# Two transformer layers with attention and routed mixture-of-experts feed-forward blocks

A Trainium2 kernel in raw Bass, and a series of changes to it. Each change is traced through the code, then its result is given.

The kernel keeps all 64 token tiles in `X` and runs two layers over 16 batches, each layer adding an attention result and the result of one of eight experts per token. `steps` pipelines the batches: every engine runs its own loop, buffers come in two halves chosen by parity, and a `Count` starts at `HEAD` batches' worth so that waits on batches before the first are already met. DVE normalizes and routes, Pool scales the rows and scatters them by indirect DMA into `sorted_x`, SP, PE, ACT and DVE run the experts slot tile by slot tile into `sorted_y`, and Pool gathers the rows back for `combine`. Semaphore waits order the engines against each other and against the DMAs. Within one engine, waits on its own counts and drains order an instruction after the one whose result it reads.

## The inputs

The reference program's inputs, by name, type and shape:

~~~text
L0_attn_x: float32 [16, 512, 128]
L0_attn_Wq: float32 [128, 128]
L0_attn_bq: float32 [128]
L0_attn_Wk: float32 [128, 128]
L0_attn_bk: float32 [128]
L0_attn_Wv: float32 [128, 128]
L0_attn_bv: float32 [128]
L0_attn_Wo: float32 [128, 128]
L0_attn_bo: float32 [128]
L0_attn_R: float32 [8, 8]
L0_ffn_rms_w: float32 [128]
L0_ffn_gate_w: float32 [8, 128]
L0_ffn_W1: float32 [8, 128, 512]
L0_ffn_b1: float32 [8, 512]
L0_ffn_W2: float32 [8, 512, 128]
L0_ffn_b2: float32 [8, 128]
L1_attn_W_DQ: float32 [64, 8]
L1_attn_W_UQ: float32 [8, 64]
L1_attn_W_DKV: float32 [128, 8]
L1_attn_W_UKV: float32 [16, 128]
L1_attn_W_QR: float32 [64, 8]
L1_attn_W_KR: float32 [64, 8]
L1_attn_W_O: float32 [8, 8]
L1_attn_q_norm_w: float32 [8]
L1_attn_k_norm_w: float32 [8]
L1_ffn_centroids: float32 [8, 128]
L1_ffn_w1: float32 [8, 128, 512]
L1_ffn_b1: float32 [8, 512]
L1_ffn_w2: float32 [8, 512, 128]
L1_ffn_b2: float32 [8, 128]
L1_ffn_gamma: float32 [8, 128]
L1_ffn_beta: float32 [8, 128]
~~~

## The kernel

This version passes the check below. Parts that the changes do not touch are left out, as marked.

~~~python
from contextlib import ExitStack
import numpy as np
import concourse.bass as bass
from concourse import mybir
F32 = mybir.dt.float32
BF16 = mybir.dt.bfloat16
I32 = mybir.dt.int32
ALU = mybir.AluOpType
ACT = mybir.ActivationFunctionType
AX_X = mybir.AxisListType.X
P = 128
D = 128
SEQ = 512
BATCHES = 16
TPB = SEQ // P
TILES = BATCHES * TPB
HEADS = 16
HD = D // HEADS
PAIRS = HEADS // 2
QUADS = HEADS // 4
E = 8
F = 512
FC = F // P
SLOT_TILES = TILES + E
HEAD = 2
X_LOADS = 4
LOW = -1e30
PARTS = [(0, 0), (1, 0), (2, 0), (0, 1), (1, 1), (0, 2)]
K_STACK = len(PARTS) * HD
K_FULL = K_STACK + 3
ARENA = 17200
LN_EPS = 1e-5
RMS_EPS0 = 1e-6
RMS_EPS1 = 1.1920929e-07
FFN_EPS1 = 1e-5
class Count:
    def __init__(self, handle, per):
        self.handle, self.per = handle, per
    def at(self, k, c):
        return k * self.per + (self.per * HEAD + c)
    def start(self, eng):
        eng.sem_inc(self.handle, self.per * HEAD)
def steps(eng, items, depth, body):
    begin = depth + depth % 2
    turns = (items - begin) // 2
    flags = lambda t: [0 <= t - s < items for s in range(depth + 1)]
    for t in range(begin):
        body(t, t % 2, t // 2, flags(t))
    if turns == 1:
        for u in range(2):
            body(begin + u, u, begin // 2, flags(begin + u))
    elif turns > 1:
        with eng.Fori(0, turns) as turn:
            for u in range(2):
                body(turn * 2 + (begin + u), u, turn + begin // 2, [True] * (depth + 1))
    for t in range(begin + 2 * turns, items + depth):
        body(t, t % 2, t // 2, flags(t))
def build(nc, x, Wq, bq, Wk, bk, Wv, bv, Wo, bo, R, rms_w, gate_w, W1, b1, W2, b2,
# ... lines 59 to 61 left out
    with ctx:
        def sb(name, shape, dt=F32):
            return ctx.enter_context(nc.sbuf_tensor(name, shape, dt))
        def sem(name):
            return ctx.enter_context(nc.semaphore(name))
        def count(name, per=1):
            return Count(sem(name), per)
        bank = [ctx.enter_context(nc.psum_tensor(f"bank{i}", [P, 512], F32)) for i in range(8)]
        sorted_x = nc.dram_tensor("sorted_x", (SLOT_TILES * P, D), F32, kind="Internal").ap()
        sorted_y = nc.dram_tensor("sorted_y", (SLOT_TILES * P, D), F32, kind="Internal").ap()
        parts_d = [nc.dram_tensor(f"parts_d{u}", (P, 6, SEQ), BF16, kind="Internal").ap() for u in range(2)]
        mrow_d = [nc.dram_tensor(f"mrow_d{h}", (24, SEQ), BF16, kind="Internal").ap() for h in range(2)]
        X = sb("X", [P, TILES, D])
# ... lines 75 to 105 left out
        PROJ = sb("PROJ", [P, 4 * P])
        nrm8 = sb("nrm8", [HD, 2])
        kwbc = sb("kwbc", [P, HD])
        MV = sb("MV", [P, TILES, 2])
        RS = sb("RS", [P, TILES])
        R2 = sb("R2", [P, TILES])
        tmp64 = sb("tmp64", [P, 4, TILES])
        LG = sb("LG", [P, TILES, E])
# ... lines 114 to 119 left out
        EID = sb("EID", [P, SLOT_TILES], I32)
        POS = sb("POS", [P, TILES], I32)
        SC = sb("SC", [P, TILES])
# ... lines 123 to 131 left out
        def carve(n, dt=F32):
            a = at_[0]
            at_[0] += n
            assert at_[0] <= ARENA, at_[0]
            v = arena[:, a:a + n]
            return v if dt == F32 else v.bitcast(dt)
# ... lines 138 to 141 left out
        qs = carve(TPB * HEADS); qr = carve(TPB * HEADS)
        kvm = carve(P); kvo = carve(P); ot = carve(SEQ)
        at_[0] = 0
        xin = [carve(P) for _ in range(2)]
# ... lines 146 to 154 left out
        ms = carve(P); rq = carve(P); rt1 = carve(P); rln = carve(P)
        qn = carve(SEQ); kn = carve(SEQ)
        r1 = carve(2 * SEQ).rearrange("p (a n) -> p a n", a=2)
        parts = carve(6 * SEQ // 2, BF16).rearrange("p (a n) -> p a n", a=6)
        qst = [carve(PAIRS * SEQ // 2, BF16).rearrange("p (a n) -> p a n", a=PAIRS) for _ in range(2)]
        kst = [carve(PAIRS * SEQ // 2, BF16).rearrange("p (a n) -> p a n", a=PAIRS) for _ in range(2)]
        mrowT = [carve(SEQ // 2, BF16) for _ in range(2)]
        MX = carve(HEADS * TPB)
        mr = carve(3 * 32)
        att = carve(SEQ)
        OTs = carve(SEQ)
        rden = carve(HEADS)
        mparts = carve(2 * 3 * 8 * TPB // 2, BF16)
        vaug = sb("vaug", [P, 2, TPB * HEADS * 32])
        junk = sb("junk", [P, 2, SEQ], BF16)
        s_x = [sem(f"x_loaded{i}") for i in range(X_LOADS)]
        s_w = sem("weights_loaded")
        s_wf0 = sem("ffn0_weights_loaded")
        s_wf1 = sem("ffn1_weights_loaded")
        s_zd = sem("sorted_x_zeroed")
        s_cst = sem("constants_ready")
        s_set_pe = sem("setup_pe")
        s_set_dv = sem("setup_dve")
        s_stat = sem("stats_step")
        s_sq = sem("sqrt_done")
        s_rt_dv = sem("routing_dve")
        s_rt_pe = sem("routing_pe")
        s_rt_ac = sem("routing_act")
        s_route = sem("routed")
        s_out = sem("out_stored")
        cB = [{n: count(f"{n}_l{l}") for n in ("b_xs", "b_T", "b_xT", "b_lg", "b_lgc")} for l in range(2)]
        cC = {n: count(n) for n in ("c_xs", "c_T", "c_xT", "c_qkv", "c_v", "c_qk", "c_proj", "c_exp", "c_kv",
                                    "c_kvm", "c_qz", "c_qzT", "c_qzTc", "c_kvo", "c_kvoc", "c_o", "c_x",
                                    "c_xr")}
        s_scat = [[sem(f"scattered_l{l}_{u}") for u in range(2)] for l in range(2)]
        cD = [{n: count(f"{n}_l{l}") for n in ("d_T", "d_xT", "d_h", "d_hs", "d_hT", "d_hb", "d_ha", "d_y",
                                               "d_ys")} for l in range(2)]
        s_xin = [[sem(f"slots_in_l{l}_{u}") for u in range(2)] for l in range(2)]
        s_yout = [[sem(f"slots_out_l{l}_{u}") for u in range(2)] for l in range(2)]
        s_gat = [[sem(f"gathered_l{l}_{u}") for u in range(2)] for l in range(2)]
        cG = [count(f"combined_l{l}") for l in range(2)]
        c_idx = [count(f"indices_l{l}") for l in range(2)]
        s_f1 = sem("ffn1_weights_folded")
        cF = {n: count(n, per) for n, per in (
            ("f_xs", 1), ("f_xadd", 1), ("f_xr", 1), ("f_A", 7), ("f_Ae", 5), ("f_va", 1), ("f_sq", 1), ("f_ms", 1),
            ("f_ln", 1), ("f_p1", 2), ("f_qn", 1), ("f_kn", 1), ("f_kn0", 1), ("f_kw", 1), ("f_r1", 2), ("f_p2", 1), ("f_p3", 1),
            ("f_S", 64), ("f_mx", 64), ("f_ST", 64), ("f_P", 64), ("f_PV", 64), ("f_O", 4), ("f_OT", 4),
            ("f_att", 4), ("f_fin", 1), ("f_mp", 2), ("f_mT", 2), ("f_mTc", 2))}
        s_parts = [sem(f"parts_written{u}") for u in range(2)]
        s_stack = [[sem(f"stack_loaded{u}{h}") for h in range(2)] for u in range(2)]
        s_mrw = [sem(f"mrow_written{h}") for h in range(2)]
        s_mrl = [sem(f"mrow_loaded{h}") for h in range(2)]
        s_one = sem("ones_in_stacks")
        counts_by_engine = {
            "pe": [c[n] for c in cB for n in ("b_T", "b_lg")] + [cC[n] for n in ("c_T", "c_qkv", "c_proj", "c_kv",
                  "c_qzT", "c_kvo", "c_o")] + [c[n] for c in cD for n in ("d_T", "d_h", "d_hT", "d_y")]
                  + [cF[n] for n in ("f_A", "f_S", "f_ST", "f_PV", "f_OT", "f_mT")],
            "dve": [c[n] for c in cB for n in ("b_xs", "b_lgc")] + [cC[n] for n in ("c_xs", "c_v", "c_kvm", "c_qz",
                   "c_qzTc", "c_kvoc", "c_x")] + [c[n] for c in cD for n in ("d_hb", "d_ys")] + cG
                   + [cF[n] for n in ("f_xs", "f_ms", "f_qn", "f_kn0", "f_r1", "f_mx", "f_att", "f_mp")],
            "act": [c["b_xT"] for c in cB] + [cC[n] for n in ("c_xT", "c_qk", "c_exp")]
                   + [c[n] for c in cD for n in ("d_xT", "d_hs", "d_ha")]
                   + [cF[n] for n in ("f_Ae", "f_ln", "f_p1", "f_p2", "f_P", "f_O", "f_mTc")],
            "pool": [cC["c_xr"]] + c_idx + [cF[n] for n in ("f_xadd", "f_xr", "f_va", "f_sq", "f_kn", "f_kw", "f_p3", "f_fin")],
        }
        tiles_of = lambda k: bass.ds(k * TPB, TPB)
        v3 = lambda ap, n: ap.rearrange("p (t c) -> p t c", t=n)
        N_W = 16 * 25
        block = ctx.enter_context(nc.Block())
        @block.sync
        def _(sp):
            small = [
                (wn[:, 0, :], Wq), (wn[:, 1, :], Wk), (wn[:, 2, :], Wv), (wn[:, 3, :], Wo),
                (vecs[:, 0:1], bq.unsqueeze(1)), (vecs[:, 1:2], bk.unsqueeze(1)), (vecs[:, 2:3], rms_w.unsqueeze(1)),
                (bvo[:, 0, :], bv.partition_broadcast(P)), (bvo[:, 1, :], bo.partition_broadcast(P)),
                (Rn[:, :], R), (gln[:, 0, :], gate_w), (gln[:, 1, :], centroids),
                (gb[0:E, :], gamma), (gb[E:2 * E, :], beta),
                (wsm[0:64, 0, 0:HD], W_DQ), (wsm[0:HD, 1, 0:64], W_UQ), (wsm[:, 2, 0:HD], W_DKV),
                (wsm[0:2 * HD, 3, :], W_UKV), (wsm[0:HD, 5, :], W_UKV[HD:2 * HD, :]),
                (wsm[0:64, 0, HD:2 * HD], W_QR), (wsm[0:64, 0, 2 * HD:3 * HD], W_KR), (wsm[0:HD, 4, 0:HD], W_O),
                (nrm8[:, 0:1], q_norm_w.unsqueeze(1)), (kwbc[:, :], k_norm_w.partition_broadcast(P)),
                (b1L[0][:, :], b1.rearrange("e (c f) -> (e c) f", c=FC)),
            ]
            assert 16 * len(small) == N_W
            xt = x.rearrange("b (t p) d -> p (b t) d", p=P)
            n_x = TILES // X_LOADS
            def load_x(i):
                sp.dma_start(X[:, i * n_x:(i + 1) * n_x, :], xt[:, i * n_x:(i + 1) * n_x, :]).then_inc(s_x[i], 16)
            load_x(0)
            for dst, src in small:
                sp.dma_start(dst, src).then_inc(s_w, 16)
            for i in range(1, X_LOADS):
                load_x(i)
            sp.wait_ge(s_cst, 1)
            zt = sorted_x.rearrange("(n p) d -> n p d", p=P)
            for n in range(SLOT_TILES // TPB):
                sp.dma_start(zt[n * TPB:(n + 1) * TPB].rearrange("t p d -> p t d"),
                             zeros512[:, :].rearrange("p (t d) -> p t d", t=TPB)).then_inc(s_zd, 16)
            for e in range(0, E, 2):
                sp.dma_start(W1s[:, e * F:(e + 2) * F].rearrange("p (e f) -> p e f", e=2),
                             W1[e:e + 2].rearrange("e d f -> d e f")).then_inc(s_wf0, 16)
                sp.dma_start(W2s[:, e * F:(e + 2) * F].rearrange("p (ec d) -> p ec d", ec=2 * FC),
                             W2[e:e + 2].rearrange("e (c p) d -> p (e c) d", p=P)).then_inc(s_wf0, 16)
            sp.dma_start(b2bc[:, :].rearrange("p (e d) -> p e d", e=E), b2.partition_broadcast(P)).then_inc(s_wf0, 16)
            def expert_io(l):
                for u in range(2):
                    sp.wait_ge(s_scat[l][u], 64 * (BATCHES // 2))
                def step(t, u, half, active):
                    if active[0]:
                        sp.wait_ge(cD[l]["d_T"].handle, cD[l]["d_T"].at(t - 2, 1))
                        sp.dma_start(xin[u], sorted_x[bass.ds(t * P, P), :]).then_inc(s_xin[l][u], 16)
                    if active[3]:
                        w = (u + 1) % 2
                        sp.wait_ge(cD[l]["d_ys"].handle, cD[l]["d_ys"].at(t - 3, 1))
                        sp.dma_start(sorted_y[bass.ds((t - 3) * P, P), :], ys[w]).then_inc(s_yout[l][w], 16)
                steps(sp, SLOT_TILES, 3, step)
            sp.wait_ge(cC["c_x"].handle, cC["c_x"].at(BATCHES - 1, 1))
            expert_io(0)
            sp.wait_ge(cD[0]["d_y"].handle, cD[0]["d_y"].at(SLOT_TILES - 1, 1))
# ... lines 274 to 282 left out
            def attention_io(t, u, half, active):
                b, w = t - 1, (u + 1) % 2
                if active[0]:
                    sp.wait_ge(cF["f_p2"].handle, cF["f_p2"].at(t, 1))
                    sp.wait_ge(cF["f_p3"].handle, cF["f_p3"].at(t, 1))
                    for h in range(2):
                        sp.wait_ge(s_stack[u][h], half * (24 * 16))
# ... lines 290 to 321 left out
            steps(sp, BATCHES, 2, attention_io)
            sp.wait_ge(cF["f_fin"].handle, cF["f_fin"].at(BATCHES - 1, 1))
            expert_io(1)
            od = out.rearrange("b (t p) d -> p (b t) d", p=P)
            def store(t, u, half, active):
                sp.wait_ge(cG[1].handle, cG[1].at(t, 1))
                sp.dma_start(od[:, tiles_of(t), :], X[:, tiles_of(t), :]).then_inc(s_out, 16)
            steps(sp, BATCHES, 0, store)
            sp.wait_ge(s_out, 16 * BATCHES)
        @block.gpsimd
        def _(pool):
            for c in counts_by_engine["pool"]:
                c.start(pool)
            g = nc.gpsimd
            g.memset(zeros512[:, :], 0.0).then_inc(s_cst, 1)
            g.memset(ident[:, :], 0.0)
            g.memset(ones512[:, :], 1.0)
# ... lines 339 to 352 left out
            g.affine_select(out=maskT[:, :], in_=rt[:, 0, 0:P], compare_op=ALU.is_ge, fill=LOW, base=0,
                            pattern=[[1, P]], channel_multiplier=-1)
            g.affine_select(out=maskS[:, SEQ - P:], in_=maskS[:, SEQ - P:], compare_op=ALU.is_ge, fill=LOW, base=0,
                            pattern=[[-1, P]], channel_multiplier=1)
            bv3 = blk[:, :].rearrange("p (h d) -> p h d", h=HEADS)
            g.affine_select(out=bv3, in_=bv3, compare_op=ALU.is_ge, fill=0.0, base=0,
                            pattern=[[-HD, HEADS], [0, HD]], channel_multiplier=1)
            pool.drain()
            g.affine_select(out=bv3, in_=bv3, compare_op=ALU.is_ge, fill=0.0, base=HD - 1,
                            pattern=[[HD, HEADS], [0, HD]], channel_multiplier=-1)
            for u in range(2):
                one_col = vaug[:, u, :].rearrange("p (th c) -> p th c", c=32)[:, :, HD:HD + 1]
                g.memset(one_col, 1.0)
            pool.drain()
            g.tensor_copy(identb[:, :], ident[:, :]).then_inc(s_cst, 1)
            def scatter(l, k, u, half):
                pool.nop(nofuse=True)
                for t in range(TPB):
                    g.indirect_dma_start(sorted_x[:, :], bass.IndirectOffsetOnAxis(ap=idx[:, u, t:t + 1], axis=0),
                                         xr[:, u, t * D:(t + 1) * D], None).then_inc(s_scat[l][u], 16)
            def scaled_rows(k, u):
                g.tensor_tensor(v3(xr[:, u, :], TPB), v3(xs[:, u, :], TPB),
                                R2[:, tiles_of(k)].unsqueeze(2).to_broadcast([P, TPB, D]), ALU.mult)
                return g.tensor_copy(idx[:, u, :], POS[:, tiles_of(k)])
            pool.wait_ge(s_route, 1)
            pool.wait_ge(s_zd, 16 * (SLOT_TILES // TPB))
            def layer0(t, u, half, active):
                pool.wait_ge(cC["c_xs"].handle, cC["c_xs"].at(t, 1))
                pool.wait_ge(s_scat[0][u], half * 64)
                scaled_rows(t, u).then_inc(cC["c_xr"].handle, 1)
                pool.wait_ge(cC["c_xr"].handle, cC["c_xr"].at(t, 1))
                scatter(0, t, u, half)
            steps(pool, BATCHES, 0, layer0)
            def gather(l):
                for u in range(2):
                    pool.wait_ge(s_yout[l][u], 16 * (SLOT_TILES // 2))
                    pool.wait_ge(s_scat[l][u], 64 * (BATCHES // 2))
                def step(t, u, half, active):
                    pool.wait_ge(cG[l].handle, cG[l].at(t - 2, 1))
                    pool.wait_ge(s_gat[l][u], half * 64)
                    pool.nop(nofuse=True)
                    g.tensor_copy(idx[:, u, :], POS[:, tiles_of(t)]).then_inc(c_idx[l].handle, 1)
                    pool.wait_ge(c_idx[l].handle, c_idx[l].at(t, 1))
                    pool.nop(nofuse=True)
                    for j in range(TPB):
                        g.indirect_dma_start(yg[:, u, j * D:(j + 1) * D], None, sorted_y[:, :],
                                             bass.IndirectOffsetOnAxis(ap=idx[:, u, j:j + 1], axis=0)) \
                            .then_inc(s_gat[l][u], 16)
                steps(pool, BATCHES, 0, step)
            gather(0)
            pool.wait_ge(cG[0].handle, cG[0].at(BATCHES - 1, 1))
            for u in range(2):
                g.memset(kst[u], 1.0)
                ins = g.memset(qst[u], 0.0)
            ins.then_inc(s_one, 1)
            pool.wait_ge(s_route, 2)
            for u in range(2):
                pool.wait_ge(s_gat[0][u], 64 * (BATCHES // 2))
            def layer1(t, u, half, active):
                if active[1]:
                    w = (u + 1) % 2
                    pool.wait_ge(cF["f_Ae"].handle, cF["f_Ae"].at(t - 1, 5))
                    pool.wait_ge(cF["f_PV"].handle, cF["f_PV"].at(t - 3, 64))
                    pool.nop(nofuse=True)
                    g.tensor_copy(vaug[:, w, :].rearrange("p (th r) -> p th r", r=32)[:, :, 0:HD],
                                  vst.rearrange("p t (h d) -> p (t h) d", d=HD)).then_inc(cF["f_va"].handle, 1)
                if active[0]:
                    pool.wait_ge(cF["f_xs"].handle, cF["f_xs"].at(t, 1))
                    pool.wait_ge(s_scat[1][u], half * 64)
                    scaled_rows(t, u).then_inc(cF["f_xr"].handle, 1)
                    g.tensor_tensor(X[:, tiles_of(t), :], X[:, tiles_of(t), :], v3(xs[:, u, :], TPB),
                                    ALU.add).then_inc(cF["f_xadd"].handle, 1)
                    pool.wait_ge(cF["f_xr"].handle, cF["f_xr"].at(t, 1))
                    scatter(1, t, u, half)
                    pool.wait_ge(cF["f_Ae"].handle, cF["f_Ae"].at(t, 5))
                    pool.wait_ge(cF["f_ms"].handle, cF["f_ms"].at(t - 1, 1))
                    qk = raw[:, :, 0:256]
                    g.tensor_tensor(v3(sq, TPB), qk, qk, ALU.mult).then_inc(cF["f_sq"].handle, 1)
                    pool.wait_ge(cF["f_kn0"].handle, cF["f_kn0"].at(t, 1))
                    k3 = kn.rearrange("p (n d) -> p n d", d=HD)
                    g.tensor_tensor(k3, k3, kwbc[:, :].unsqueeze(1).to_broadcast([P, SEQ // HD, HD]),
                                    ALU.mult).then_inc(cF["f_kw"].handle, 1)
                    pool.wait_ge(cF["f_kw"].handle, cF["f_kw"].at(t, 1))
                    g.tensor_tensor(v3(kn, TPB), v3(kn, TPB), raw[:, :, 256:384], ALU.add) \
                        .then_inc(cF["f_kn"].handle, 1)
                    pool.wait_ge(cF["f_p2"].handle, cF["f_p2"].at(t, 1))
                    for a in range(2):
                        ins = g.tensor_tensor(parts[:, 3 * a + 2, :], r1[:, a, :], parts[:, 3 * a + 1, :],
                                              ALU.subtract)
                    ins.then_inc(cF["f_p3"].handle, 1)
                if active[2]:
                    pool.wait_ge(cF["f_att"].handle, cF["f_att"].at(t - 2, 4))
                    g.tensor_tensor(X[:, tiles_of(t - 2), :], X[:, tiles_of(t - 2), :], v3(att, TPB), ALU.add) \
                        .then_inc(cF["f_fin"].handle, 1)
            steps(pool, BATCHES, 2, layer1)
            gather(1)
        @block.vector
        def _(dve):
# ... lines 451 to 453 left out
            def tt(out, a, b, op):
                return v.tensor_tensor(out, a, b, op)
            dve.wait_ge(s_cst, 2)
            dve.wait_ge(s_w, N_W)
            v.tensor_scalar(sqblk[:, :], blk[:, :], -0.5 / HD, None, ALU.mult).then_inc(s_set_dv, 1)
# ... lines 459 to 486 left out
            ins.then_inc(s_set_dv, 1)
            def stats_of_batch(k):
                for t in range(TPB):
                    v.bn_stats(st6[:, t, :], X[:, k * TPB + t, :])
                dve.drain()
                for t in range(TPB):
                    v.bn_aggr(mv4[:, t, :], st6[:, t, :])
                dve.drain()
                return v.tensor_copy(MV[:, tiles_of(k), :], mv4[:, :, :])
# ... lines 496 to 511 left out
            def norms(eps2):
                dve.drain()
                v.tensor_scalar(tmp64[:, 3, :], MV[:, :, 1], LN_EPS, None, ALU.add)
                rsqrt64(RS[:, :], tmp64[:, 3, :])
                tt(tmp64[:, 3, :], RS[:, :], RS[:, :], ALU.mult)
                dve.drain()
                tt(tmp64[:, 3, :], tmp64[:, 3, :], MV[:, :, 1], ALU.mult)
                dve.drain()
                v.tensor_scalar(tmp64[:, 3, :], tmp64[:, 3, :], eps2, None, ALU.add)
                rsqrt64(R2[:, :], tmp64[:, 3, :])
# ... lines 522 to 527 left out
            def logits(l):
                c = cB[l]
                def step(t, u, half, active):
                    if active[0]:
                        dve.wait_ge(c["b_T"].handle, c["b_T"].at(t - 2, 1))
                        normalize(t, u).then_inc(c["b_xs"].handle, 1)
                    if active[1]:
                        w = (u + 1) % 2
                        dve.wait_ge(c["b_lg"].handle, c["b_lg"].at(t - 1, 1))
                        v.tensor_copy(LG[:, tiles_of(t - 1), :],
                                      v3(bank[2 + w][:, 0:TPB * E], TPB)).then_inc(c["b_lgc"].handle, 1)
                steps(dve, BATCHES, 1, step)
            n_pe = [0]
            def route(l):
# ... lines 542 to 597 left out
                tt(rs8[:, 5, :], rs8[:, 4, :], rs8[:, 3, :], ALU.subtract)
                tt(rj[:, :, :], iotaJ[:, :].unsqueeze(2).to_broadcast([P, SLOT_TILES, E]),
                   rs8[:, 4, :].unsqueeze(1).to_broadcast([P, SLOT_TILES, E]), ALU.is_ge)
                dve.drain()
                v.tensor_reduce(rjs[:, :], rj[:, :, :], AX_X, ALU.add)
# ... lines 603 to 607 left out
                v.tensor_copy(EID[:, :], rjs[:, :])
                e3 = lambda i: rt[:, i, :].rearrange("p (e t) -> p e t", e=E)
                tt(e3(2), e3(2), rs8[:, 7, :].unsqueeze(2).to_broadcast([P, E, TILES]), ALU.add)
                dve.drain()
                tt(e3(2), e3(2), ohE[:, :, :], ALU.mult)
                dve.drain()
                v.tensor_reduce(tmp64[:, 0, :], rt[:, 2, :].rearrange("p (e t) -> p t e", e=E), AX_X, ALU.add)
                dve.drain()
                v.tensor_copy(POS[:, :], tmp64[:, 0, :]).then_inc(s_route, 1)
            for i in range(X_LOADS):
                dve.wait_ge(s_x[i], 16)
                first = i * (BATCHES // X_LOADS)
                steps(dve, BATCHES // X_LOADS, 0, lambda t, u, half, active, first=first: stats_of_batch(t + first))
            norms(RMS_EPS0)
            logits(0)
            route(0)
            dve.wait_ge(s_wf0, 16 * 9)
            v.tensor_scalar(W1s[:, :], W1s[:, :], vecs[:, 2:3], None, ALU.mult)
            def attention0(t, u, half, active):
                c = cC
                w = (u + 1) % 2
                if active[0]:
                    dve.wait_ge(c["c_T"].handle, c["c_T"].at(t - 2, 1))
                    dve.wait_ge(c["c_xr"].handle, c["c_xr"].at(t - 2, 1))
                    normalize(t, u).then_inc(c["c_xs"].handle, 1)
                if active[1]:
                    dve.wait_ge(c["c_qkv"].handle, c["c_qkv"].at(t - 1, 1))
                    dve.wait_ge(c["c_kv"].handle, c["c_kv"].at(t - 3 + 0, 1))
                    tt(v3(v_s[w], TPB), v3(bank[3][:, :], TPB),
                       bvo[:, 0, :].unsqueeze(1).to_broadcast([P, TPB, D]), ALU.add).then_inc(c["c_v"].handle, 1)
                if active[2]:
                    k = t - 2
# ... lines 640 to 648 left out
                    tt(qz.rearrange("p (n d) -> p n d", d=HD), q3,
                       qr.unsqueeze(2).to_broadcast([P, TPB * HEADS, HD]), ALU.mult).then_inc(c["c_qz"].handle, 1)
                    dve.wait_ge(c["c_kv"].handle, c["c_kv"].at(k, 1))
                    tt(kvm, bank[7][:, 0:P], blk[:, :], ALU.mult).then_inc(c["c_kvm"].handle, 1)
# ... lines 653 to 665 left out
                def step(t, u, half, active):
                    if active[1]:
                        k, w = t - 1, (u + 1) % 2
                        dve.wait_ge(c["d_hT"].handle, c["d_hT"].at(k, 1))
                        dve.wait_ge(c["d_ha"].handle, c["d_ha"].at(k - 2, 1))
                        e = dve.value_load(EID[0:1, bass.ds(k, 1)], min_val=0, max_val=E - 1)
                        tt(v3(hb[w], FC), v3(bank[3 + w][:, :], FC),
                           b1T[:, bass.ds(e * FC, FC)].unsqueeze(2).to_broadcast([P, FC, P]), ALU.add) \
                            .then_inc(c["d_hb"].handle, 1)
                    if active[2]:
                        k, w = t - 2, u
                        dve.wait_ge(c["d_y"].handle, c["d_y"].at(k, 1))
                        dve.wait_ge(s_yout[l][w], (half - 1) * 16)
                        e = dve.value_load(EID[0:1, bass.ds(k, 1)], min_val=0, max_val=E - 1)
                        tt(ys[w], bank[5 + w][:, 0:D], b2bc[:, bass.ds(e * D, D)], ALU.add) \
                            .then_inc(c["d_ys"].handle, 1)
                steps(dve, SLOT_TILES, 2, step)
            def combine(l, with_stats):
                def step(t, u, half, active):
                    dve.wait_ge(s_gat[l][u], half * 64 + 64)
                    if l == 1:
                        dve.wait_ge(cF["f_fin"].handle, cF["f_fin"].at(t, 1))
                    for j in range(TPB):
                        ins = v.scalar_tensor_tensor(out=X[:, t * TPB + j, :], in0=yg[:, u, j * D:(j + 1) * D],
                                                     scalar=SC[:, bass.ds(t * TPB + j, 1)], op0=ALU.mult,
                                                     in1=X[:, t * TPB + j, :], op1=ALU.add)
                    ins.then_inc(cG[l].handle, 1)
                    if with_stats:
                        dve.drain()
                        stats_of_batch(t)
                steps(dve, BATCHES, 0, step)
            experts(0)
            combine(0, True)
            norms(FFN_EPS1)
            logits(1)
# ... lines 701 to 711 left out
            def attention1(t, u, half, active):
                c = cF
                a, b, k = t, t - 1, t - 2
                w = (u + 1) % 2
                def at(name, i, n):
                    dve.wait_ge(c[name].handle, c[name].at(i, n))
                def maximum(n):
                    h, qt = s_items[n]
                    width = (qt + 1) * P
                    at("f_S", b, n + 1)
                    at("f_mx", b, n - 1)
                    dve.nop(nofuse=True)
                    v.tensor_tensor_reduce(out=junk[:, n % 2, 0:width], in0=bank[n % 2][:, 0:width],
                                           in1=maskS[:, SEQ - width:], scale=1.0, scalar=3 * LOW,
                                           op0=ALU.add, op1=ALU.max, accum_out=MX[:, qt * HEADS + h:qt * HEADS + h + 1]) \
                        .then_inc(c["f_mx"].handle, 1)
                def max_parts(h):
                    m3 = MX.rearrange("p (q h) -> p q h", q=TPB)[:, :, 8 * h:8 * h + 8]
                    r = [mr[:, 32 * i:32 * i + 32].rearrange("p (q h) -> p q h", q=TPB) for i in range(3)]
                    mp = mparts[:, 96 * h:96 * h + 96].rearrange("p (q s h) -> p q s h", q=TPB, s=3)
                    dve.drain()
                    v.tensor_scalar(r[0], m3, -1.0, None, ALU.mult)
# ... lines 734 to 742 left out
                def prepare(n):
                    if n == 0:
                        at("f_A", a - 2, 1)
                        at("f_xadd", a - 2, 1)
                        normalize(a, u).then_inc(c["f_xs"].handle, 1)
                    if n == 20:
                        at("f_sq", a, 1)
                        v.tensor_reduce(ms, sq.rearrange("p (n d) -> p n d", d=HD), AX_X, ALU.add)
                        dve.drain()
                        v.tensor_scalar(ms, ms, 1.0 / HD, RMS_EPS1, ALU.mult, ALU.add).then_inc(c["f_ms"].handle, 1)
                    if n == 26:
# ... lines 754 to 764 left out
                        for i, dst in ((1, kn), (0, qn)):
                            src = raw[:, :, 128 * i:128 * i + 128].rearrange("p t (h d) -> p t h d", d=HD)
                            ins = tt(dst.rearrange("p (t h d) -> p t h d", t=TPB, d=HD), src,
                                     r4[:, i].unsqueeze(3).to_broadcast([P, TPB, HEADS, HD]), ALU.mult)
                            ins.then_inc(c["f_kn0" if i else "f_qn"].handle, 1)
                    if n in (40, 46):
                        i = 0 if n == 40 else 1
# ... lines 772 to 774 left out
                        if i == 0:
                            v.scalar_tensor_tensor(out=r1[:, 0, :], in0=src, scalar=vecs[:, 3:4], op0=ALU.mult,
                                                   in1=parts[:, 0, :], op1=ALU.subtract).then_inc(c["f_r1"].handle, 1)
                        else:
                            tt(r1[:, 1, :], src, parts[:, 3, :], ALU.subtract).then_inc(c["f_r1"].handle, 1)
                def normalized_output(qd):
                    at("f_OT", k, qd + 1)
# ... lines 782 to 786 left out
                    tt(att.rearrange("p (t g j d) -> p t g j d", t=TPB, g=QUADS, d=HD)[:, :, qd],
                       o4[:, :, :, 0:HD], rden.rearrange("p (t j) -> p t j", t=TPB).unsqueeze(3)
                       .to_broadcast([P, TPB, 4, HD]), ALU.mult).then_inc(c["f_att"].handle, 1)
                for n in range(64):
                    if active[0]:
# ... lines 792 to 806 left out
        def _(act):
# ... lines 808 to 810 left out
            def root(n):
                act.wait_ge(s_stat, n)
                s.activation(tmp64[:, 1, :], tmp64[:, 0, :], ACT.Sqrt).then_inc(s_sq, 1)
            def transposed(l):
                c = cB[l]
                def step(t, u, half, active):
                    act.wait_ge(c["b_T"].handle, c["b_T"].at(t, 1))
                    act.wait_ge(c["b_lg"].handle, c["b_lg"].at(t - 2, 1))
                    s.copy(xT[:, u, :], bank[u][:, :]).then_inc(c["b_xT"].handle, 1)
                steps(act, BATCHES, 0, step)
# ... lines 821 to 847 left out
                def step(t, u, half, active):
                    if active[0]:
                        act.wait_ge(c["d_T"].handle, c["d_T"].at(t, 1))
                        act.wait_ge(c["d_h"].handle, c["d_h"].at(t - 2, 1))
                        s.copy(xinT[u], bank[0][:, u * P:u * P + P]).then_inc(c["d_xT"].handle, 1)
                        act.wait_ge(c["d_h"].handle, c["d_h"].at(t, 1))
                        act.wait_ge(c["d_hT"].handle, c["d_hT"].at(t - 2, 1))
                        s.copy(hs[u], bank[1 + u][:, :]).then_inc(c["d_hs"].handle, 1)
                    if active[1]:
                        k, w = t - 1, (u + 1) % 2
                        act.wait_ge(c["d_hb"].handle, c["d_hb"].at(k, 1))
                        act.wait_ge(c["d_y"].handle, c["d_y"].at(k - 2, 1))
                        s.activation(ha[w], hb[w], func).then_inc(c["d_ha"].handle, 1)
# ... lines 861 to 866 left out
            s.activation(tmp64[:, 2, :], tmp64[:, 2, :], ACT.Exp, scale=-1.0).then_inc(s_rt_ac, 1)
            act.wait_ge(s_route, 2)
            def attention1(t, u, half, active):
                c = cF
                a, b, k = t, t - 1, t - 2
                def at(name, i, n):
                    act.wait_ge(c[name].handle, c[name].at(i, n))
                def prepare(n):
# ... lines 875 to 887 left out
                    if n == 23:
                        at("f_ms", a, 1)
                        s.activation(rln, ms, ACT.Ln)
                        act.drain()
                        s.activation(rq, rln, ACT.Exp, scale=-0.5).then_inc(c["f_ln"].handle, 1)
                    if n in (39, 45):
                        i = 0 if n == 39 else 1
                        at("f_A", a, 6 + i)
                        if i == 0:
                            act.wait_ge(s_parts[(u + 1) % 2], (half + u) * 16)
                            s.activation(parts[:, 0, :], bank[6][:, :], ACT.Identity, scale=vecs[:, 3:4]) \
                                .then_inc(cF["f_p1"].handle, 1)
                        else:
                            s.copy(parts[:, 3, :], bank[6][:, :]).then_inc(cF["f_p1"].handle, 1)
                    if n == 50:
                        at("f_r1", a, 2)
                        s.copy(parts[:, 1, :], r1[:, 0, :])
                        s.copy(parts[:, 4, :], r1[:, 1, :]).then_inc(c["f_p2"].handle, 1)
                def max_rows(h):
                    at("f_mT", b, h + 1)
                    act.wait_ge(s_mrw[h], b * 16)
                    s.copy(mrowT[h][0:24, :], bank[7][:, 0:256].bitcast(BF16)[0:24, :]) \
                        .then_inc(c["f_mTc"].handle, 1)
# ... lines 911 to 927 left out
            def evacuate_output(act, at, k, qd):
                at("f_PV", k, 16 * qd + 16)
                at("f_OT", k, qd)
                s.copy(OTs, bank[4 + qd % 2][:, :]).then_inc(cF["f_O"].handle, 1)
# ... lines 932 to 934 left out
        def _(pe):
            for c in counts_by_engine["pe"]:
                c.start(pe)
            mm = nc.tensor.matmul
            def product(out, lhsT, rhs, start=True, stop=True, skip=False):
                return mm(out, lhsT, rhs, start=start, stop=stop, skip_group_check=skip)
            def transpose(out, in_, n=P):
                return nc.tensor.transpose(out, in_, ident[0:n, 0:n])
            pe.wait_ge(s_cst, 2)
            pe.wait_ge(s_w, N_W)
            for i in range(4):
# ... lines 946 to 962 left out
            def logits(l):
                c = cB[l]
                def step(t, u, half, active):
                    if active[0]:
                        pe.wait_ge(c["b_xs"].handle, c["b_xs"].at(t, 1))
                        pe.wait_ge(c["b_xT"].handle, c["b_xT"].at(t - 2, 1))
                        for j in range(TPB):
                            ins = transpose(bank[u][:, j * P:(j + 1) * P], xs[:, u, j * D:(j + 1) * D])
                        ins.then_inc(c["b_T"].handle, 1)
                    if active[1]:
                        k, w = t - 1, (u + 1) % 2
                        pe.wait_ge(c["b_xT"].handle, c["b_xT"].at(k, 1))
                        pe.wait_ge(c["b_lgc"].handle, c["b_lgc"].at(k - 2, 1))
                        for j in range(TPB):
                            ins = product(bank[2 + w][:, j * E:(j + 1) * E], xT[:, w, j * P:(j + 1) * P], glT[:, l, :])
                        ins.then_inc(c["b_lg"].handle, 1)
                steps(pe, BATCHES, 1, step)
            def route(l):
                pe.wait_ge(s_rt_dv, 2 * l + 2)
                oh = ohE[:, :, :].rearrange("p e t -> p (e t)")
                product(bank[0][:, :], onesb[:, :], oh)
                product(bank[1][:, :], tri[:, :], oh).then_inc(s_rt_pe, 1)
            pe.wait_ge(s_set_dv, 4)
            logits(0)
            route(0)
            pe.wait_ge(s_route, 1)
            def attention0(t, u, half, active):
                c = cC
# ... lines 991 to 1038 left out
            def experts(l):
                c = cD[l]
                def step(t, u, half, active):
                    w = (u + 1) % 2
                    if active[0]:
                        pe.wait_ge(s_xin[l][u], half * 16 + 16)
                        pe.wait_ge(c["d_xT"].handle, c["d_xT"].at(t - 2, 1))
                        transpose(bank[0][:, u * P:u * P + P], xin[u]).then_inc(c["d_T"].handle, 1)
                    if active[2]:
                        k = t - 2
                        pe.wait_ge(c["d_ha"].handle, c["d_ha"].at(k, 1))
                        pe.wait_ge(c["d_ys"].handle, c["d_ys"].at(k - 2, 1))
                        e = pe.value_load(EID[0:1, bass.ds(k, 1)], min_val=0, max_val=E - 1)
                        for j in range(FC):
                            ins = product(bank[5 + u][:, 0:D], ha[u][:, j * P:(j + 1) * P],
                                          W2s[:, bass.ds(e * (FC * D) + j * D, D)], start=(j == 0), stop=(j == FC - 1))
                        ins.then_inc(c["d_y"].handle, 1)
                    if active[0]:
                        pe.wait_ge(c["d_xT"].handle, c["d_xT"].at(t, 1))
                        pe.wait_ge(c["d_hs"].handle, c["d_hs"].at(t - 2, 1))
                        e = pe.value_load(EID[0:1, bass.ds(t, 1)], min_val=0, max_val=E - 1)
                        product(bank[1 + u][:, :], xinT[u], W1s[:, bass.ds(e * F, F)]).then_inc(c["d_h"].handle, 1)
                    if active[1]:
                        k = t - 1
                        pe.wait_ge(c["d_hs"].handle, c["d_hs"].at(k, 1))
                        pe.wait_ge(c["d_hb"].handle, c["d_hb"].at(k - 2, 1))
                        for j in range(FC):
                            ins = transpose(bank[3 + w][:, j * P:(j + 1) * P], hs[w][:, j * P:(j + 1) * P])
                        ins.then_inc(c["d_hT"].handle, 1)
                steps(pe, SLOT_TILES, 2, step)
            pe.wait_ge(cC["c_x"].handle, cC["c_x"].at(BATCHES - 1, 1))
            experts(0)
            logits(1)
            route(1)
            pe.wait_ge(s_route, 2)
            pe.wait_ge(s_wf1, 16 * 10)
            transpose(bank[1][:, 0:E * FC], b1L[1][:, :], E * FC)
# ... lines 1076 to 1082 left out
            def attention1(t, u, half, active):
# ... lines 1084 to 1086 left out
                def at(name, i, n):
                    pe.wait_ge(c[name].handle, c[name].at(i, n))
# ... lines 1089 to 1129 left out
                def values(n):
# ... lines 1131 to 1142 left out
                    product(bank[4 + qd % 2][32 * j:32 * j + 32, kt * P:SEQ], va, Pb[:, n % 4, 0:SEQ - kt * P],
                            start=(kt == 0), stop=(kt == TPB - 1), skip=True).then_inc(c["f_PV"].handle, 1)
                def output_T(qd):
                    at("f_O", k, qd + 1)
# ... lines 1147 to 1183 left out
            def stacked(t, u, half):
                return (half + u) * (16 * 24)
            steps(pe, BATCHES, 2, attention1)
            pe.wait_ge(cF["f_att"].handle, cF["f_att"].at(BATCHES - 1, 4))
            experts(1)
_INS = ['L0_attn_x', 'L0_attn_Wq', 'L0_attn_bq', 'L0_attn_Wk', 'L0_attn_bk', 'L0_attn_Wv', 'L0_attn_bv', 'L0_attn_Wo',
        'L0_attn_bo', 'L0_attn_R', 'L0_ffn_rms_w', 'L0_ffn_gate_w', 'L0_ffn_W1', 'L0_ffn_b1', 'L0_ffn_W2', 'L0_ffn_b2',
        'L1_attn_W_DQ', 'L1_attn_W_UQ', 'L1_attn_W_DKV', 'L1_attn_W_UKV', 'L1_attn_W_QR', 'L1_attn_W_KR', 'L1_attn_W_O',
        'L1_attn_q_norm_w', 'L1_attn_k_norm_w', 'L1_ffn_centroids', 'L1_ffn_w1', 'L1_ffn_b1', 'L1_ffn_w2', 'L1_ffn_b2',
        'L1_ffn_gamma', 'L1_ffn_beta']
def kernel(**inputs):
    from concourse import bacc
    from concourse.bass_utils import run_bass_kernel_spmd
    nc = bacc.Bacc("TRN2", target_bir_lowering=False, num_devices=1)
    nc.disable_value_cache = True
    arrays, args = {}, []
    for name in _INS:
        a = np.ascontiguousarray(inputs[name])
        arrays[f"in_{name}"] = a
        args.append(nc.dram_tensor(f"in_{name}", a.shape, mybir.dt.from_np(a.dtype), kind="ExternalInput").ap())
    args.append(nc.dram_tensor("out_x", (BATCHES, SEQ, D), F32, kind="ExternalOutput").ap())
    build(nc, *args)
    r = run_bass_kernel_spmd(nc, [arrays], core_ids=[0])
    return r.results[0]["out_x"]
~~~

## The check

Each version is built for the chip and then run in the instruction-level simulator with its race detector on. The run must end, and the outputs must be finite and agree with the reference within bounds. A version can fail by a data race (a PSUM bank conflict among them), a semaphore race, a deadlock, NaN or inf, wrong values, a read of memory that it has not written, or a refusal by the build. The simulator fills memory that was never written with NaN and refuses most reads of bytes that still belong to an earlier tile.

## Change 1, to the kernel above

~~~diff
--- before.py
+++ after.py
@@ -366,7 +366,6 @@
             pool.drain()
             g.tensor_copy(identb[:, :], ident[:, :]).then_inc(s_cst, 1)
             def scatter(l, k, u, half):
-                pool.nop(nofuse=True)
                 for t in range(TPB):
                     g.indirect_dma_start(sorted_x[:, :], bass.IndirectOffsetOnAxis(ap=idx[:, u, t:t + 1], axis=0),
                                          xr[:, u, t * D:(t + 1) * D], None).then_inc(s_scat[l][u], 16)
@@ -393,7 +392,6 @@
                     pool.nop(nofuse=True)
                     g.tensor_copy(idx[:, u, :], POS[:, tiles_of(t)]).then_inc(c_idx[l].handle, 1)
                     pool.wait_ge(c_idx[l].handle, c_idx[l].at(t, 1))
-                    pool.nop(nofuse=True)
                     for j in range(TPB):
                         g.indirect_dma_start(yg[:, u, j * D:(j + 1) * D], None, sorted_y[:, :],
                                              bass.IndirectOffsetOnAxis(ap=idx[:, u, j:j + 1], axis=0)) \
@@ -413,7 +411,6 @@
                     w = (u + 1) % 2
                     pool.wait_ge(cF["f_Ae"].handle, cF["f_Ae"].at(t - 1, 5))
                     pool.wait_ge(cF["f_PV"].handle, cF["f_PV"].at(t - 3, 64))
-                    pool.nop(nofuse=True)
                     g.tensor_copy(vaug[:, w, :].rearrange("p (th r) -> p th r", r=32)[:, :, 0:HD],
                                   vst.rearrange("p t (h d) -> p (t h) d", d=HD)).then_inc(cF["f_va"].handle, 1)
                 if active[0]:
@@ -422,7 +419,7 @@
                     scaled_rows(t, u).then_inc(cF["f_xr"].handle, 1)
                     g.tensor_tensor(X[:, tiles_of(t), :], X[:, tiles_of(t), :], v3(xs[:, u, :], TPB),
                                     ALU.add).then_inc(cF["f_xadd"].handle, 1)
-                    pool.wait_ge(cF["f_xr"].handle, cF["f_xr"].at(t, 1))
+                    pool.drain()
                     scatter(1, t, u, half)
                     pool.wait_ge(cF["f_Ae"].handle, cF["f_Ae"].at(t, 5))
                     pool.wait_ge(cF["f_ms"].handle, cF["f_ms"].at(t - 1, 1))
@@ -430,9 +427,8 @@
                     g.tensor_tensor(v3(sq, TPB), qk, qk, ALU.mult).then_inc(cF["f_sq"].handle, 1)
                     pool.wait_ge(cF["f_kn0"].handle, cF["f_kn0"].at(t, 1))
                     k3 = kn.rearrange("p (n d) -> p n d", d=HD)
-                    g.tensor_tensor(k3, k3, kwbc[:, :].unsqueeze(1).to_broadcast([P, SEQ // HD, HD]),
-                                    ALU.mult).then_inc(cF["f_kw"].handle, 1)
-                    pool.wait_ge(cF["f_kw"].handle, cF["f_kw"].at(t, 1))
+                    g.tensor_tensor(k3, k3, kwbc[:, :].unsqueeze(1).to_broadcast([P, SEQ // HD, HD]), ALU.mult)
+                    pool.drain()
                     g.tensor_tensor(v3(kn, TPB), v3(kn, TPB), raw[:, :, 256:384], ALU.add) \
                         .then_inc(cF["f_kn"].handle, 1)
                     pool.wait_ge(cF["f_p2"].handle, cF["f_p2"].at(t, 1))
~~~

The change deletes three `pool.nop` calls, before the scatter DMAs, the gather DMAs and the `vaug` copy, and replaces the Pool waits on `f_xr` and `f_kw` in `layer1` with `pool.drain()`. Two things are to be checked: whether `xr`, `idx` and the scaled `kn` are fully written before their next Pool readers start, and whether the `vaug` copy still starts only after both `f_Ae` and `f_PV` are reached.

`scaled_rows` issues a `g.tensor_tensor` into `xr[:, u, :]` and a `g.tensor_copy` into `idx[:, u, :]`. In `layer1` the add into `X` follows, then `pool.drain()`, then the four DMAs of `scatter`. The Trainium skill's page "PSUM — Partial Sum Buffer" states that a drain waits for the engine to go fully idle, so all eight cores have finished both writes before a DMA is issued. For `kn`, the multiply by `kwbc` stands before a second drain and the add of `raw[:, :, 256:384]` after it. `layer0` and `gather` keep their waits for t + 3 on `c_xr` and `c_idx`, and no printed line waits for `f_kw` any more.

Both waits before the `vaug` copy are still in Pool's program. `f_Ae` must reach 5(t - 1) + 15, which includes the five increments of batch t - 1. `f_PV` must reach 64t on a count that starts at 128. At t = 3 that is 192: all 64 products of batch 0, the previous user of that half, are done. A nop touches no memory and increments nothing, so both conditions remain.

Verdict: it passes the check.

Result: the version passed the check.

## Change 2, on top of change 1

~~~diff
--- before.py
+++ after.py
@@ -23,7 +23,6 @@
 FC = F // P
 SLOT_TILES = TILES + E
 HEAD = 2
-X_LOADS = 4
 LOW = -1e30
 PARTS = [(0, 0), (1, 0), (2, 0), (0, 1), (1, 1), (0, 2)]
 K_STACK = len(PARTS) * HD
@@ -166,8 +165,8 @@
         rden = carve(HEADS)
         mparts = carve(2 * 3 * 8 * TPB // 2, BF16)
         vaug = sb("vaug", [P, 2, TPB * HEADS * 32])
-        junk = sb("junk", [P, 2, SEQ], BF16)
-        s_x = [sem(f"x_loaded{i}") for i in range(X_LOADS)]
+        junk = sb("junk", [P, SEQ], BF16)
+        s_x = sem("x_loaded")
         s_w = sem("weights_loaded")
         s_wf0 = sem("ffn0_weights_loaded")
         s_wf1 = sem("ffn1_weights_loaded")
@@ -193,11 +192,10 @@
         s_yout = [[sem(f"slots_out_l{l}_{u}") for u in range(2)] for l in range(2)]
         s_gat = [[sem(f"gathered_l{l}_{u}") for u in range(2)] for l in range(2)]
         cG = [count(f"combined_l{l}") for l in range(2)]
-        c_idx = [count(f"indices_l{l}") for l in range(2)]
         s_f1 = sem("ffn1_weights_folded")
         cF = {n: count(n, per) for n, per in (
             ("f_xs", 1), ("f_xadd", 1), ("f_xr", 1), ("f_A", 7), ("f_Ae", 5), ("f_va", 1), ("f_sq", 1), ("f_ms", 1),
-            ("f_ln", 1), ("f_p1", 2), ("f_qn", 1), ("f_kn", 1), ("f_kn0", 1), ("f_kw", 1), ("f_r1", 2), ("f_p2", 1), ("f_p3", 1),
+            ("f_ln", 1), ("f_p1", 2), ("f_qn", 1), ("f_kn", 1), ("f_kn0", 1), ("f_r1", 2), ("f_p2", 1), ("f_p3", 1),
             ("f_S", 64), ("f_mx", 64), ("f_ST", 64), ("f_P", 64), ("f_PV", 64), ("f_O", 4), ("f_OT", 4),
             ("f_att", 4), ("f_fin", 1), ("f_mp", 2), ("f_mT", 2), ("f_mTc", 2))}
         s_parts = [sem(f"parts_written{u}") for u in range(2)]
@@ -215,7 +213,7 @@
             "act": [c["b_xT"] for c in cB] + [cC[n] for n in ("c_xT", "c_qk", "c_exp")]
                    + [c[n] for c in cD for n in ("d_xT", "d_hs", "d_ha")]
                    + [cF[n] for n in ("f_Ae", "f_ln", "f_p1", "f_p2", "f_P", "f_O", "f_mTc")],
-            "pool": [cC["c_xr"]] + c_idx + [cF[n] for n in ("f_xadd", "f_xr", "f_va", "f_sq", "f_kn", "f_kw", "f_p3", "f_fin")],
+            "pool": [cC["c_xr"]] + [cF[n] for n in ("f_xadd", "f_xr", "f_va", "f_sq", "f_kn", "f_p3", "f_fin")],
         }
         tiles_of = lambda k: bass.ds(k * TPB, TPB)
         v3 = lambda ap, n: ap.rearrange("p (t c) -> p t c", t=n)
@@ -236,15 +234,13 @@
                 (b1L[0][:, :], b1.rearrange("e (c f) -> (e c) f", c=FC)),
             ]
             assert 16 * len(small) == N_W
-            xt = x.rearrange("b (t p) d -> p (b t) d", p=P)
-            n_x = TILES // X_LOADS
-            def load_x(i):
-                sp.dma_start(X[:, i * n_x:(i + 1) * n_x, :], xt[:, i * n_x:(i + 1) * n_x, :]).then_inc(s_x[i], 16)
-            load_x(0)
+            xd = x.rearrange("b (t p) d -> b p t d", p=P)
+            sp.dma_start(X[:, 0:TPB, :], xd[0]).then_inc(s_x, 16)
             for dst, src in small:
                 sp.dma_start(dst, src).then_inc(s_w, 16)
-            for i in range(1, X_LOADS):
-                load_x(i)
+            xt = x.rearrange("b (t p) d -> p (b t) d", p=P)
+            for b in range(1, BATCHES):
+                sp.dma_start(X[:, b * TPB:(b + 1) * TPB, :], xt[:, b * TPB:(b + 1) * TPB, :]).then_inc(s_x, 16)
             sp.wait_ge(s_cst, 1)
             zt = sorted_x.rearrange("(n p) d -> n p d", p=P)
             for n in range(SLOT_TILES // TPB):
@@ -379,7 +375,7 @@
                 pool.wait_ge(cC["c_xs"].handle, cC["c_xs"].at(t, 1))
                 pool.wait_ge(s_scat[0][u], half * 64)
                 scaled_rows(t, u).then_inc(cC["c_xr"].handle, 1)
-                pool.wait_ge(cC["c_xr"].handle, cC["c_xr"].at(t, 1))
+                pool.drain()
                 scatter(0, t, u, half)
             steps(pool, BATCHES, 0, layer0)
             def gather(l):
@@ -389,9 +385,8 @@
                 def step(t, u, half, active):
                     pool.wait_ge(cG[l].handle, cG[l].at(t - 2, 1))
                     pool.wait_ge(s_gat[l][u], half * 64)
-                    pool.nop(nofuse=True)
-                    g.tensor_copy(idx[:, u, :], POS[:, tiles_of(t)]).then_inc(c_idx[l].handle, 1)
-                    pool.wait_ge(c_idx[l].handle, c_idx[l].at(t, 1))
+                    g.tensor_copy(idx[:, u, :], POS[:, tiles_of(t)])
+                    pool.drain()
                     for j in range(TPB):
                         g.indirect_dma_start(yg[:, u, j * D:(j + 1) * D], None, sorted_y[:, :],
                                              bass.IndirectOffsetOnAxis(ap=idx[:, u, j:j + 1], axis=0)) \
@@ -610,10 +605,10 @@
                 v.tensor_reduce(tmp64[:, 0, :], rt[:, 2, :].rearrange("p (e t) -> p t e", e=E), AX_X, ALU.add)
                 dve.drain()
                 v.tensor_copy(POS[:, :], tmp64[:, 0, :]).then_inc(s_route, 1)
-            for i in range(X_LOADS):
-                dve.wait_ge(s_x[i], 16)
-                first = i * (BATCHES // X_LOADS)
-                steps(dve, BATCHES // X_LOADS, 0, lambda t, u, half, active, first=first: stats_of_batch(t + first))
+            def stats0(t, u, half, active):
+                dve.wait_ge(s_x, t * 16 + 16)
+                stats_of_batch(t)
+            steps(dve, BATCHES, 0, stats0)
             norms(RMS_EPS0)
             logits(0)
             route(0)
@@ -715,9 +710,7 @@
                     h, qt = s_items[n]
                     width = (qt + 1) * P
                     at("f_S", b, n + 1)
-                    at("f_mx", b, n - 1)
-                    dve.nop(nofuse=True)
-                    v.tensor_tensor_reduce(out=junk[:, n % 2, 0:width], in0=bank[n % 2][:, 0:width],
+                    v.tensor_tensor_reduce(out=junk[:, 0:width], in0=bank[n % 2][:, 0:width],
                                            in1=maskS[:, SEQ - width:], scale=1.0, scalar=3 * LOW,
                                            op0=ALU.add, op1=ALU.max, accum_out=MX[:, qt * HEADS + h:qt * HEADS + h + 1]) \
                         .then_inc(c["f_mx"].handle, 1)
@@ -1191,7 +1184,6 @@
     from concourse import bacc
     from concourse.bass_utils import run_bass_kernel_spmd
     nc = bacc.Bacc("TRN2", target_bir_lowering=False, num_devices=1)
-    nc.disable_value_cache = True
     arrays, args = {}, []
     for name in _INS:
         a = np.ascontiguousarray(inputs[name])
~~~

The change loads `X` per batch on one semaphore `s_x`, makes `junk` a single buffer without its `f_mx` wait, replaces the `c_xr` and `c_idx` waits with drains, and drops `disable_value_cache`. Two things are to be checked: whether `s_x` at `t * 16 + 16` implies that batch `t` of `X` has landed, and whether successive `tensor_tensor_reduce` writes to `junk` are ordered.

Sixteen DMAs load `X`, one per batch. SP issues them with no wait between them, and each adds 16 to the one semaphore `s_x`. `stats0` waits for `t * 16 + 16`, then `bn_stats` reads the tiles of batch t. The Trainium skill's page "DMA: Bandwidth & Descriptors" states that the 16 arrives as single increments from engines that finish independently, and that DMAs in flight on one semaphore can fill each other's count.

At t = 1 the wait is for 32. Batch 0 complete gives 16, batch 1 short of one engine gives 15, and another engine already through batch 2 gives 1. The sum passes the wait while eight partitions of batch 1 have not landed. The value does not say which DMA reached it: a semaphore race.

`junk` is a second fault. Every `tensor_tensor_reduce` writes it from column 0, and `maximum` waits only for `f_S`, a PE count. It is met later: `stats0` runs before `norms(RMS_EPS0)`, while `maximum` belongs to `attention1` in the second layer.

Verdict: it fails with a semaphore race.

Result: the version failed with a semaphore race.

~~~text
SemaphoreRace: DVE (I-12042) waits for semaphore $100 x_loaded >= 32, which can be met by SP (I-78) (incremented it to 32) and also by SP (I-92) (incremented it to 256): on hardware the wait may pass after either.
~~~

## Change 3, to the kernel above

~~~diff
--- before.py
+++ after.py
@@ -366,7 +366,6 @@
             pool.drain()
             g.tensor_copy(identb[:, :], ident[:, :]).then_inc(s_cst, 1)
             def scatter(l, k, u, half):
-                pool.nop(nofuse=True)
                 for t in range(TPB):
                     g.indirect_dma_start(sorted_x[:, :], bass.IndirectOffsetOnAxis(ap=idx[:, u, t:t + 1], axis=0),
                                          xr[:, u, t * D:(t + 1) * D], None).then_inc(s_scat[l][u], 16)
@@ -390,10 +389,8 @@
                 def step(t, u, half, active):
                     pool.wait_ge(cG[l].handle, cG[l].at(t - 2, 1))
                     pool.wait_ge(s_gat[l][u], half * 64)
-                    pool.nop(nofuse=True)
-                    g.tensor_copy(idx[:, u, :], POS[:, tiles_of(t)]).then_inc(c_idx[l].handle, 1)
-                    pool.wait_ge(c_idx[l].handle, c_idx[l].at(t, 1))
-                    pool.nop(nofuse=True)
+                    g.tensor_copy(idx[:, u, :], POS[:, tiles_of(t)])
+                    pool.drain()
                     for j in range(TPB):
                         g.indirect_dma_start(yg[:, u, j * D:(j + 1) * D], None, sorted_y[:, :],
                                              bass.IndirectOffsetOnAxis(ap=idx[:, u, j:j + 1], axis=0)) \
@@ -413,7 +410,6 @@
                     w = (u + 1) % 2
                     pool.wait_ge(cF["f_Ae"].handle, cF["f_Ae"].at(t - 1, 5))
                     pool.wait_ge(cF["f_PV"].handle, cF["f_PV"].at(t - 3, 64))
-                    pool.nop(nofuse=True)
                     g.tensor_copy(vaug[:, w, :].rearrange("p (th r) -> p th r", r=32)[:, :, 0:HD],
                                   vst.rearrange("p t (h d) -> p (t h) d", d=HD)).then_inc(cF["f_va"].handle, 1)
                 if active[0]:
~~~

The change deletes the `pool.nop` calls in `scatter`, `gather` and before the `vaug` copy, and replaces the `c_idx` increment and wait in `gather` with `pool.drain()`. Two things are to be checked: whether `idx` is completely written before the gather DMAs read it, and whether the copy into `vaug` still starts only after both its `f_Ae` and `f_PV` waits are met.

Each step of `gather` waits for `s_gat[l][u]` at `half * 64`, four DMAs of 16 for every earlier step on that half, so no older gather still uses `idx[:, u, :]`. The `g.tensor_copy` from `POS` then writes it, `pool.drain()` follows, and four DMAs read `idx[:, u, j:j + 1]`. A drain waits until the engine is idle, so all eight cores have written their partitions of `idx` before the first DMA is issued. No printed line waits for `c_idx` any more. In `scatter` the DMAs still follow the waits on `c_xr` and `f_xr` for t + 3, on counts that start at 2 and grow by one with each batch's `idx` copy.

The copy into `vaug[:, w, :]` comes after two waits in Pool's program order. `f_Ae.at(t - 1, 5)` is 5t + 10, which for t = 1 is the start of 10 plus five increments. `f_PV.at(t - 3, 64)` is 64t, which at t = 3 is the start of 128 plus the 64 products of batch 0. The deleted nop carried no increment and no operand, so the copy still needs both values.

Verdict: it passes the check.

Result: the version passed the check.

## Change 4, on top of change 1

~~~diff
--- before.py
+++ after.py
@@ -23,7 +23,6 @@
 FC = F // P
 SLOT_TILES = TILES + E
 HEAD = 2
-X_LOADS = 4
 LOW = -1e30
 PARTS = [(0, 0), (1, 0), (2, 0), (0, 1), (1, 1), (0, 2)]
 K_STACK = len(PARTS) * HD
@@ -166,8 +165,8 @@
         rden = carve(HEADS)
         mparts = carve(2 * 3 * 8 * TPB // 2, BF16)
         vaug = sb("vaug", [P, 2, TPB * HEADS * 32])
-        junk = sb("junk", [P, 2, SEQ], BF16)
-        s_x = [sem(f"x_loaded{i}") for i in range(X_LOADS)]
+        junk = sb("junk", [P, SEQ], BF16)
+        s_x = sem("x_loaded")
         s_w = sem("weights_loaded")
         s_wf0 = sem("ffn0_weights_loaded")
         s_wf1 = sem("ffn1_weights_loaded")
@@ -193,11 +192,10 @@
         s_yout = [[sem(f"slots_out_l{l}_{u}") for u in range(2)] for l in range(2)]
         s_gat = [[sem(f"gathered_l{l}_{u}") for u in range(2)] for l in range(2)]
         cG = [count(f"combined_l{l}") for l in range(2)]
-        c_idx = [count(f"indices_l{l}") for l in range(2)]
         s_f1 = sem("ffn1_weights_folded")
         cF = {n: count(n, per) for n, per in (
             ("f_xs", 1), ("f_xadd", 1), ("f_xr", 1), ("f_A", 7), ("f_Ae", 5), ("f_va", 1), ("f_sq", 1), ("f_ms", 1),
-            ("f_ln", 1), ("f_p1", 2), ("f_qn", 1), ("f_kn", 1), ("f_kn0", 1), ("f_kw", 1), ("f_r1", 2), ("f_p2", 1), ("f_p3", 1),
+            ("f_ln", 1), ("f_p1", 2), ("f_qn", 1), ("f_kn", 1), ("f_kn0", 1), ("f_r1", 2), ("f_p2", 1), ("f_p3", 1),
             ("f_S", 64), ("f_mx", 64), ("f_ST", 64), ("f_P", 64), ("f_PV", 64), ("f_O", 4), ("f_OT", 4),
             ("f_att", 4), ("f_fin", 1), ("f_mp", 2), ("f_mT", 2), ("f_mTc", 2))}
         s_parts = [sem(f"parts_written{u}") for u in range(2)]
@@ -215,7 +213,7 @@
             "act": [c["b_xT"] for c in cB] + [cC[n] for n in ("c_xT", "c_qk", "c_exp")]
                    + [c[n] for c in cD for n in ("d_xT", "d_hs", "d_ha")]
                    + [cF[n] for n in ("f_Ae", "f_ln", "f_p1", "f_p2", "f_P", "f_O", "f_mTc")],
-            "pool": [cC["c_xr"]] + c_idx + [cF[n] for n in ("f_xadd", "f_xr", "f_va", "f_sq", "f_kn", "f_kw", "f_p3", "f_fin")],
+            "pool": [cC["c_xr"]] + [cF[n] for n in ("f_xadd", "f_xr", "f_va", "f_sq", "f_kn", "f_p3", "f_fin")],
         }
         tiles_of = lambda k: bass.ds(k * TPB, TPB)
         v3 = lambda ap, n: ap.rearrange("p (t c) -> p t c", t=n)
@@ -236,15 +234,13 @@
                 (b1L[0][:, :], b1.rearrange("e (c f) -> (e c) f", c=FC)),
             ]
             assert 16 * len(small) == N_W
-            xt = x.rearrange("b (t p) d -> p (b t) d", p=P)
-            n_x = TILES // X_LOADS
-            def load_x(i):
-                sp.dma_start(X[:, i * n_x:(i + 1) * n_x, :], xt[:, i * n_x:(i + 1) * n_x, :]).then_inc(s_x[i], 16)
-            load_x(0)
+            xd = x.rearrange("b (t p) d -> b p t d", p=P)
+            sp.dma_start(X[:, 0:TPB, :], xd[0]).then_inc(s_x, 16)
             for dst, src in small:
                 sp.dma_start(dst, src).then_inc(s_w, 16)
-            for i in range(1, X_LOADS):
-                load_x(i)
+            xt = x.rearrange("b (t p) d -> p (b t) d", p=P)
+            for b in range(1, BATCHES):
+                sp.dma_start(X[:, b * TPB:(b + 1) * TPB, :], xt[:, b * TPB:(b + 1) * TPB, :]).then_inc(s_x, 16)
             sp.wait_ge(s_cst, 1)
             zt = sorted_x.rearrange("(n p) d -> n p d", p=P)
             for n in range(SLOT_TILES // TPB):
@@ -379,7 +375,7 @@
                 pool.wait_ge(cC["c_xs"].handle, cC["c_xs"].at(t, 1))
                 pool.wait_ge(s_scat[0][u], half * 64)
                 scaled_rows(t, u).then_inc(cC["c_xr"].handle, 1)
-                pool.wait_ge(cC["c_xr"].handle, cC["c_xr"].at(t, 1))
+                pool.drain()
                 scatter(0, t, u, half)
             steps(pool, BATCHES, 0, layer0)
             def gather(l):
@@ -389,9 +385,8 @@
                 def step(t, u, half, active):
                     pool.wait_ge(cG[l].handle, cG[l].at(t - 2, 1))
                     pool.wait_ge(s_gat[l][u], half * 64)
-                    pool.nop(nofuse=True)
-                    g.tensor_copy(idx[:, u, :], POS[:, tiles_of(t)]).then_inc(c_idx[l].handle, 1)
-                    pool.wait_ge(c_idx[l].handle, c_idx[l].at(t, 1))
+                    g.tensor_copy(idx[:, u, :], POS[:, tiles_of(t)])
+                    pool.drain()
                     for j in range(TPB):
                         g.indirect_dma_start(yg[:, u, j * D:(j + 1) * D], None, sorted_y[:, :],
                                              bass.IndirectOffsetOnAxis(ap=idx[:, u, j:j + 1], axis=0)) \
@@ -610,10 +605,10 @@
                 v.tensor_reduce(tmp64[:, 0, :], rt[:, 2, :].rearrange("p (e t) -> p t e", e=E), AX_X, ALU.add)
                 dve.drain()
                 v.tensor_copy(POS[:, :], tmp64[:, 0, :]).then_inc(s_route, 1)
-            for i in range(X_LOADS):
-                dve.wait_ge(s_x[i], 16)
-                first = i * (BATCHES // X_LOADS)
-                steps(dve, BATCHES // X_LOADS, 0, lambda t, u, half, active, first=first: stats_of_batch(t + first))
+            def stats0(t, u, half, active):
+                dve.wait_ge(s_x, t * 16 + 16)
+                stats_of_batch(t)
+            steps(dve, BATCHES, 0, stats0)
             norms(RMS_EPS0)
             logits(0)
             route(0)
@@ -715,9 +710,7 @@
                     h, qt = s_items[n]
                     width = (qt + 1) * P
                     at("f_S", b, n + 1)
-                    at("f_mx", b, n - 1)
-                    dve.nop(nofuse=True)
-                    v.tensor_tensor_reduce(out=junk[:, n % 2, 0:width], in0=bank[n % 2][:, 0:width],
+                    v.tensor_tensor_reduce(out=junk[:, 0:width], in0=bank[n % 2][:, 0:width],
                                            in1=maskS[:, SEQ - width:], scale=1.0, scalar=3 * LOW,
                                            op0=ALU.add, op1=ALU.max, accum_out=MX[:, qt * HEADS + h:qt * HEADS + h + 1]) \
                         .then_inc(c["f_mx"].handle, 1)
~~~

The change loads `X` batch by batch on one semaphore `s_x`, makes `junk` a single buffer without the `f_mx` wait and nop, and replaces the `c_xr` and `c_idx` waits with drains. Two things are to be checked: whether consecutive `tensor_tensor_reduce` writes to `junk` are ordered, and whether `s_x` at `t * 16 + 16` implies that batch `t` of `X` has landed.

`junk` is now `[P, SEQ]`, and each `tensor_tensor_reduce` writes `junk[:, 0:width]` with a width of at least 128, so consecutive items overlap in columns 0 to 127. `maximum` waits only for `f_S`, which PE increments, and the two items read different banks, `bank[n % 2]`. No printed line makes the later write wait for the earlier one. This is a fault, but it lies in `attention1`, deep in DVE's program.

`stats0` comes much earlier, before `norms(RMS_EPS0)`. It waits for `s_x` at `t * 16 + 16` and lets `bn_stats` read batch t. SP issues all sixteen loads of `X` without a wait among them, each adding 16 to `s_x`. A load over 128 partitions runs on 16 engines, each of which adds 1 when its own share has landed, and no engine waits for another.

For t = 1 the count 32 can be 16 from batch 0, 15 from batch 1 and 1 from batch 2. One engine's eight partitions of batch 1 are then still missing. Different loads can satisfy the same wait, so it is a semaphore race, met before `junk`.

Verdict: it fails with a semaphore race.

Result: the version failed with a semaphore race.

~~~text
SemaphoreRace: DVE (I-17159) waits for semaphore $100 x_loaded >= 32, which can be met by SP (I-78) (incremented it to 32) and also by SP (I-92) (incremented it to 256): on hardware the wait may pass after either.
~~~

## Change 5, on top of change 3

~~~diff
--- before.py
+++ after.py
@@ -379,7 +379,7 @@
                 pool.wait_ge(cC["c_xs"].handle, cC["c_xs"].at(t, 1))
                 pool.wait_ge(s_scat[0][u], half * 64)
                 scaled_rows(t, u).then_inc(cC["c_xr"].handle, 1)
-                pool.wait_ge(cC["c_xr"].handle, cC["c_xr"].at(t, 1))
+                pool.drain()
                 scatter(0, t, u, half)
             steps(pool, BATCHES, 0, layer0)
             def gather(l):
@@ -410,6 +410,7 @@
                     w = (u + 1) % 2
                     pool.wait_ge(cF["f_Ae"].handle, cF["f_Ae"].at(t - 1, 5))
                     pool.wait_ge(cF["f_PV"].handle, cF["f_PV"].at(t - 3, 64))
+                    pool.nop(nofuse=True)
                     g.tensor_copy(vaug[:, w, :].rearrange("p (th r) -> p th r", r=32)[:, :, 0:HD],
                                   vst.rearrange("p t (h d) -> p (t h) d", d=HD)).then_inc(cF["f_va"].handle, 1)
                 if active[0]:
~~~

The change replaces the Pool wait on `c_xr` in `layer0` with `pool.drain()`, keeping the increment, and puts a `pool.nop` back before the `vaug` copy in `layer1`. Two things are to be checked: whether `xr` and `idx` are both completely written before the DMAs of `scatter` read them, and whether the `vaug` copy starts only after its `f_Ae` and `f_PV` waits are met.

In `layer0` Pool waits for `s_scat[0][u]` at `half * 64`: four DMAs of 16 for each earlier batch on that half, so `xr[:, u, :]` and `idx[:, u, :]` are free. `scaled_rows` then issues the multiply into `xr` and the copy into `idx`, `pool.drain()` follows, and `scatter` issues its four DMAs. A drain ends only when the engine is fully idle, which covers both instructions on all eight cores, so both buffers are complete before the first DMA. The increment of `c_xr` stays on the copy, so DVE's wait for `c_xr` at t + 1 in `attention0` still gets its one count per batch above the start of 2. `layer1` keeps its own wait on `f_xr`.

Before the `vaug` copy Pool waits for `f_Ae` at 5t + 10 and for `f_PV` at 64t, and only then come the nop and the copy. From t = 3 the second value includes all 64 products of batch t - 3, which read the same half. The nop has no operand and no increment; standing after the waits, it lets the copy start no earlier.

Verdict: it passes the check.

Result: the version passed the check.
